# A change to a kernel

A Trainium2 kernel in raw Bass. Each change is traced through the code before it is run; then its result is given, and at the end why.

## The inputs

From the reference program:

~~~python
kernel_name = 'mk_vit_tower_cls_d2_tok_img1024_r4_108501'
~~~

The reference program's inputs, by name, type and shape:

~~~text
x: float32 [8, 1, 512, 256]
cls_tok: float32 [1, 1, 256]
L0_tok_w_qkv: float32 [768, 256]
L0_tok_b_qkv: float32 [768]
L0_tok_w_out: float32 [256, 256]
L0_tok_b_out: float32 [256]
L0_attn_W_alpha_w: float32 [256, 256]
L0_attn_W_alpha_b: float32 [256]
L0_attn_W_B_w: float32 [256, 256]
L0_attn_W_B_b: float32 [256]
L0_attn_W_C_w: float32 [256, 256]
L0_attn_W_C_b: float32 [256]
L0_attn_D_param: float32 [256]
L0_attn_ln_w: float32 [256]
L0_attn_ln_b: float32 [256]
L0_ffn_w1: float32 [1024, 256]
L0_ffn_conv_w: float32 [1024, 1, 3]
L0_ffn_conv_b: float32 [1024]
L0_ffn_w2: float32 [256, 1024]
L1_attn_W_in: float32 [1024, 256]
L1_attn_conv_w: float32 [512, 1, 4]
L1_attn_conv_b: float32 [512]
L1_attn_A_log: float32 [512, 16]
L1_attn_W_dt: float32 [512, 64]
L1_attn_b_dt: float32 [512]
L1_attn_W_B: float32 [16, 256]
L1_attn_W_C: float32 [16, 256]
L1_attn_W_out: float32 [256, 512]
L1_ffn_w_gate: float32 [1024, 256]
L1_ffn_w_up: float32 [1024, 256]
L1_ffn_w_down: float32 [256, 1024]
~~~

## The kernel

This version passes the check below. Parts that the changes do not touch are left out, as marked.

~~~python
from contextlib import ExitStack
import numpy as np
import concourse.bass as bass
from concourse import mybir
F32 = mybir.dt.float32
BF16 = mybir.dt.bfloat16
ALU = mybir.AluOpType
ACT = mybir.ActivationFunctionType
AX_X = mybir.AxisListType.X
RADD = bass.bass_isa.ReduceOp.add
B, S, D = 8, 512, 256
T = S + 1
P = 128
KT = D // P
H, HD = 16, 16
HG = 4
NG = H // HG
QT = S // P
HID = 1024
HT = HID // P
DI, NS, DTR = 512, 16, 64
DT = DI // P
PAIR = 2
# ... lines 24 to 29 left out
BANK = 512
ROWS_MAX = 6 * HD
KROWS = ROWS_MAX + 2
# ... lines 33 to 111 left out
FILLS = {}
for _i, _f in enumerate(plan_fills()):
    if _f:
        FILLS[_f] = (_i % 4, sum(1 for _s, _ in FILLS.values() if _s == _i % 4))
NFILL = [sum(1 for s, _ in FILLS.values() if s == k) for k in range(4)]
# ... lines 117 to 125 left out
def shift_places():
    todo = [(h, t) for h in range(HEADS) for t in range(QT)]
    at = {}
    for s in range(LAG_ST, STEPS):
        for t in range(QT):
# ... lines 131 to 135 left out
VALUES = {LAG_PV + HG * g + t: [(g, t)] for g in range(2, 5) for t in range(QT)}
VALUES.update({n + s: [(g, t) for t in ts] for g, s in ((0, 12), (1, 15)) for n, ts in enumerate(((0,), (1,), (2, 3)))})
VALUES.update({30: [(5, 0)], 31: [(5, 1)], 32: [(5, 2), (5, 3)], 34: [(6, t) for t in range(QT)],
               STEPS - 1: [(7, t) for t in range(QT)]})
# ... lines 140 to 145 stand in the diff
        for t in range(QT):
            if s < HEADS:
                u.append(("S", s, t))
            if t == M_TILE:
# ... lines 150 to 155 left out
def build(nc, x, w, scratch, out):
    with ExitStack() as ctx:
# ... lines 158 to 160 left out
        def signal(name):
            signals.append(ctx.enter_context(nc.semaphore(name)))
            return signals[-1]
# ... lines 164 to 175 left out
        sel = sb("sel", [96, 32], BF16)
        ones96 = sb("ones96", [96, P], BF16)
        bc0 = sb("bc0", [96, PAIR, 32], BF16)
        first = sb("first", [P, PAIR, 32])
        b0 = sb("b0", [P, PAIR, NS, DT])
# ... lines 181 to 184 left out
        ident = sb("ident", [P, P])
# ... lines 186 to 195 left out
        bcp = sb("bcp", [96, PAIR, T + 1], BF16)
        big = sb("big", [P, 2 * (2 * HT * T + 16)])
# ... lines 198 to 210 left out
        W8 = HT * T + 8
# ... lines 212 to 223 left out
        def big_un(p):
            o = p * 2 * W8
            return big[:, o:o + KT * T].rearrange("p (c t) -> p c t", c=KT)
        def big_sq(p):
            o = p * 2 * W8 + KT * T
            return big[:, o:o + KT * T].rearrange("p (c t) -> p c t", c=KT)
        def big4(p, n):
            o = p * 2 * W8 + 2 * KT * T + n * DT * T
            return big[:, o:o + DT * T].rearrange("p (c t) -> p c t", c=DT)
# ... lines 233 to 238 left out
        def mid4(p, n):
            o = p * 4 * DT * T + n * DT * T
            return mid[:, o:o + DT * T].rearrange("p (c t) -> p c t", c=DT)
# ... lines 242 to 244 left out
        def tap(c, k):
            o = 3 * PE_CONV.index(c) + k
            return onorm[:, :, :].rearrange("p g q -> p (g q)")[:, o * P:(o + 1) * P]
        W4 = DT * S
        def st(n, i):
            o = (0, 3)[n] * W4 + i % (3, 2)[n] * W4
            return big[:, o:o + W4].rearrange("p (c t) -> p c t", c=DT)
        def c_row(i):
            o = 5 * W4 + (i % 2) * S
            return big[:, o:o + S]
        def b_row(i):
# ... lines 256 to 262 stand in the diff
            o = s * 2 * BANK + BANK - SPLIT
            return psum[0:rows, o:o + T]
        def flat_slot(name, p):
            s, _ = FILLS[name, p]
            return psum[:, s * 2 * BANK:s * 2 * BANK + BANK]
        def chunk(name, p, c):
            s, _ = FILLS[name, p]
            bank = psum[:, s * 2 * BANK:s * 2 * BANK + len(CHUNKS) * P].rearrange("p (c m) -> p c m", m=P)
            return bank[:, c]
        def unit(key):
            b = UNITS[key] % 3
            return psum[:, b * BANK:(b + 1) * BANK]
        def normed(r):
            if r < NG:
                return onorm[:, r]
            return spare_v[r - 2] if r < NG + 2 else big[:, (r - NG - 2) * S:(r - NG - 1) * S]
        def st_unit(v):
            o = (4 + 2 * (v % 2)) * BANK
            return psum[:, o:o + 2 * BANK].rearrange("p (k q) -> p k q", k=2)
        pv_bank = psum[:, 3 * BANK:4 * BANK]
# ... lines 283 to 291 stand in the diff
        weights_in = ctx.enter_context(nc.semaphore("weights_in"))
        raw_in = ctx.enter_context(nc.semaphore("raw_in"))
        setup_pool = ctx.enter_context(nc.semaphore("setup_pool"))
        setup_dve = ctx.enter_context(nc.semaphore("setup_dve"))
        setup_act = ctx.enter_context(nc.semaphore("setup_act"))
# ... lines 297 to 299 left out
        full = [signal(f"slot{k}_full") for k in range(4)]
# ... lines 301 to 355 left out
        bc_split = signal("bc_split")
# ... lines 357 to 360 left out
        dt_ready = signal("dt_ready")
        dtx_ready = signal("dtx_ready")
        b_spread = signal("b_spread")
        c_spread = signal("c_spread")
# ... lines 365 to 370 stand in the diff
        b_copied = signal("b_copied")
        b_pool = signal("b_pool")
        tail_pool = signal("tail_pool")
        tail_dve = signal("tail_dve")
        y_tail = signal("y_tail")
        scanned = signal("scanned")
        hc_ready = signal("hc_ready")
        y_summed = signal("y_summed")
        gated = signal("gated")
# ... lines 380 to 413 left out
        readers = {}
        for p in range(PAIR):
            for k, name in enumerate(QK_ORDER):
                readers[name, p] = (qk_rest, 12 + k + 1 if p else 3 * k + 1)
            for q in (0, 2, 3, 4):
                readers[f"mean{q}", p] = (ln_centered, ln_of(q, p))
                readers[f"var{q}", p] = (ln_rstd, 2 * PAIR * max(q, 1) + (2 * p if q == 4 else p) + 1)
            for q in range(4):
                readers[f"T{q}", p] = (token_max, 2 * q_of(q, p))
                readers[f"I{q}", p] = (rows_copied, 2 * q_of(q, p) - 1)
                readers[f"S{q}", p] = (rows_copied, 2 * q_of(q, p))
            for c in range(2):
                readers[f"v{c}", p] = (v_ready, 2 * p + c + 1)
                readers[f"a{c}", p] = (alpha_ready, 2 * p + c + 1)
                readers[f"u{c}", p] = (u_ready, 2 * p + c + 1)
                readers[f"c{c}", p] = (h1_part, 2 * p + c + 1)
                readers[f"g{c}", p] = (res_scaled, 2 * p + c + 1)
                readers[f"y{c}", p] = (res_scaled, 2 * PAIR + 2 * p + c + 1)
                readers[f"w{c}", p] = (h3_ready, 3 * p + c + 2)
            for c in range(HT):
                if c in PE_CONV:
                    readers[f"v{c}c", p] = (f_silu, HT * p + c + 1)
                readers[f"f{c}", p] = (f_copied if c in POOL_F else f_dve, tile_count(POOL_F, p, c))
                readers[f"G{c}", p] = (g_copied if c in POOL_G else g_dve, tile_count(POOL_G, p, c))
                readers[f"U{c}", p] = (prod, HT * p + c + 1)
            for c in range(DT):
                readers[f"x{c}", p] = (m_tap, 3 * (DT * p + c) + 3)
# ... lines 441 to 447 stand in the diff
            eng.wait_ge(full[s], n + 1)
        block = ctx.enter_context(nc.Block())
        @block.sync
        def _(sp):
# ... lines 452 to 454 left out
            for n, (_, name) in enumerate(raw_w):
                v = w[name].rearrange("(k p) c -> p k c", p=P)
                sp.dma_start(big[:, n * raw_n:(n + 1) * raw_n].rearrange("p (k c) -> p k c", k=v.shape[1]),
# ... lines 458 to 466 left out
            def turn(i, last):
# ... lines 468 to 496 left out
                def stack_max(m):
                    h0, n = MAX_GROUPS[m]
                    sp.wait_ge(unit_free, UNITS["M", m] + 1)
                    for c in range(2):
                        sp.dma_start(q_stack[ROWS_MAX + c:ROWS_MAX + c + 1, h0 % H:h0 % H + n, :],
                                     nm_rows[0:QT * n, c, :]).then_inc(nm_stacked, 16)
# ... lines 503 to 533 left out
        def _(pe):
# ... lines 535 to 537 left out
            def turn_products(i):
# ... lines 539 to 543 left out
                def fill(name, p, products, rows=P):
                    slot_free(name, p)
                    o = slot(name, p, rows)
                    for a, b in ((0, SPLIT), (SPLIT, T)):
                        for n, (lhs, rhs) in enumerate(products):
                            mm = nc.tensor.matmul(o[:, a:b], lhs, rhs[:, a:b], start=(n == 0),
# ... lines 550 to 557 left out
                def convolve(p, c):
                    slot_free(f"v{c}c", p)
                    o, f = slot(f"v{c}c", p), padded(p, c)
                    for a, b in ((0, SPLIT), (SPLIT, T)):
                        for k in range(3):
                            mm = nc.tensor.matmul(o[:, a:b], tap(c, k), f[:, a + k:b + k], start=(k == 0), stop=(k == 2))
# ... lines 564 to 578 left out
                def token_maxima(q, pairs=range(PAIR)):
                    for p in pairs:
# ... lines 581 to 589 left out
                        for c, (t0, n) in enumerate(CHUNKS):
                            mm = nc.tensor.transpose(chunk(f"T{q}", p, c)[0:n, :], mid1(p, 6)[:, t0:t0 + n], ident[:, :])
                        mm.then_inc(full[FILLS[f"T{q}", p][0]], 1)
                def token_rows(q, pairs=range(PAIR)):
                    for p in pairs:
                        if f"I{q}_{p}" in WARM:
                            warm(f"I{q}", p, WARM[f"I{q}_{p}"])
                        for name, which, step in (("I", 2, q_inverse(q, p)), ("S", 3, q_step(q, p, Q_STEPS[q]))):
# ... lines 598 to 600 left out
                            for c, (t0, n) in enumerate(CHUNKS):
                                mm = nc.tensor.matmul(o[:, t0:t0 + n], tok[0:n, p, which, c:c + 1].broadcast_to([n, P]),
                                                      ident[0:n, 0:n], start=True, stop=True)
                            mm.then_inc(full[FILLS[f"{name}{q}", p][0]], 1)
                def down_project(f, name, wt):
                    for p in range(PAIR):
                        for c in range(KT):
                            slot_free(f"{name}{c}", p)
                        for tiles in (range(DVE_TILES), range(DVE_TILES, HT)):
# ... lines 610 to 613 left out
                            for c in range(KT):
                                o = slot(f"{name}{c}", p)
                                for a, b in ((0, SPLIT), (SPLIT, T)):
                                    for k in tiles:
                                        mm = nc.tensor.matmul(o[:, a:b], wt[:, k, c * P:(c + 1) * P],
# ... lines 619 to 622 left out
                def heads_product(name, p):
                    slot_free(name, p)
                    wt, c = (wq if name[0] == "q" else wk), int(name[1])
                    for k in range(KT):
                        mm = nc.tensor.matmul(flat_slot(name, p), wt[:, k, c * P:(c + 1) * P], xin[:, p, k],
                                              start=(k == 0), stop=(k == KT - 1))
                    mm.then_inc(full[FILLS[name, p][0]], 1)
                def v_product(p, c):
                    slot_free(f"v{c}", p)
                    o = flat_slot(f"v{c}", p).rearrange("p (t e) -> p t e", t=2)
                    for t in range(2):
                        q0 = (2 * c + t) * P
                        for k in range(KT):
                            mm = nc.tensor.matmul(o[:, t], xin[:, p, k, q0:q0 + P], wv[:, k],
# ... lines 637 to 646 left out
                    nc.tensor.matmul(unit(("S", h, t)), q_stack[0:ROWS_MAX, h % H, t * P:(t + 1) * P],
                                                  k_stack[0:ROWS_MAX, h % H, :], start=True, stop=True).then_inc(
                                                      unit_full, 1)
                def shifted(h, t):
# ... lines 651 to 658 left out
                    mm = nc.tensor.matmul(st_unit(v)[:, t % 2], k_stack[0:KROWS, h % H, t * P:(t + 1) * P],
# ... lines 660 to 662 left out
                def values(g, t):
# ... lines 664 to 667 left out
                    for j in range(HG):
                        mm = nc.tensor.matmul(pv_bank[32 * j:32 * j + 32, :], vaug[:, g // NG, t, HG * (g % NG) + j],
# ... lines 670 to 672 left out
                def project_group(p, c, g):
                    mm = nc.tensor.matmul(unit(("O", p, c)), wo[:, g, c * P:(c + 1) * P], normed(NG * p + g),
# ... lines 675 to 677 left out
                for s in range(STEPS):
                    for t in range(QT):
# ... lines 680 to 686 left out
                        if t == M_TILE:
                            for m, (h0, n) in enumerate(MAX_GROUPS):
                                if s == h0 + n:
                                    unit_ready(("M", m))
                                    pe.wait_ge(unit_free, UNITS["S", s - 1, QT - 1] + 1)
                                    nc.tensor.transpose(unit(("M", m))[0:QT * n, 0:P], negmax[:, m % 2, 0:QT * n],
                                                        ident[:, :]).then_inc(unit_full, 1)
# ... lines 694 to 762 left out
                        pe.wait_ge(ln_normed, q_of(3, p))
                    fill("bc", p, [(wbc[:, k], big_un(p)[:, k]) for k in range(KT)], rows=96)
                step_products(1)
                inputs("x", wx, 0)
# ... lines 767 to 774 stand in the diff
                pe.wait_ge(z_silu, DT * PAIR)
                pe.wait_ge(bc_split, 6 * PAIR)
                def spread_row(k, r, o):
                    return nc.tensor.matmul(o, sel[:, r:r + 1].broadcast_to([96, P]), bcp[:, k // NS, 1:T],
                                            start=True, stop=True)
                def spread_b(k):
                    if k:
                        pe.wait_ge(b_copied, k)
                    spread_row(k, k % NS, b_psum).then_inc(b_spread, 1)
                def spread_c(k):
                    if k:
# ... lines 786 to 801 stand in the diff
                        for k in range(DT):
                            mm = nc.tensor.matmul(c_psum[:, PAIR * c:PAIR * c + PAIR], wout[:, k, c * P:(c + 1) * P],
                                                  y0[:, k, :], start=(k == 0), stop=(k == DT - 1))
                    mm.then_inc(w_first_full, 1)
                def project(o, p, c):
                    for k in range(DT):
                        mm = nc.tensor.matmul(o, wout[:, k, c * P:(c + 1) * P], mid4(p, 0)[:, k, 1:T],
                                              start=(k == 0), stop=(k == DT - 1))
                    return mm
                spread_b(0)
                project_first()
                spread_b(1)
                spread_c(0)
# ... lines 815 to 822 stand in the diff
                            pe.wait_ge(w_copied, 1)
                        else:
                            pe.wait_ge(b_copied, NS * PAIR)
# ... lines 826 to 832 stand in the diff
                    else:
                        pe.wait_ge(tail_dve, c - TAIL_DVE + 1)
                    nc.tensor.matmul(y_psum[:, c], ident[:, :], st(1, PAIR * NS - 1)[:, c], start=False,
                                     stop=True).then_inc(y_tail, 1)
# ... lines 837 to 842 left out
                def project_last(c):
                    slot_free(f"w{c}", 1)
                    project(flat_slot(f"w{c}", 1), 1, c).then_inc(full[FILLS[f"w{c}", 1][0]], 1)
                pe.wait_ge(scanned, DT * NS * PAIR)
                mean4(0)
                pe.wait_ge(c_copied, NS * PAIR)
                pe.wait_ge(tail_dve, DT - TAIL_DVE)
                pe.wait_ge(gated, PAIR * DT)
# ... lines 851 to 873 left out
                for s in range(4):
                    pe.wait_ge(full[s], NFILL[s])
                pe.drain().then_inc(pe_done, 1)
            def first_products(turn):
# ... lines 878 to 880 left out
                for name in QK_ORDER:
                    wt, c = (wq if name[0] == "q" else wk), int(name[1])
                    for k in range(KT):
                        mm = nc.tensor.matmul(flat_slot(name, 0), wt[:, k, c * P:(c + 1) * P], xin[:, 0, k],
                                              start=(k == 0), stop=(k == KT - 1))
                    mm.then_inc(full[FILLS[name, 0][0]], 1)
# ... lines 887 to 892 left out
        def _(act):
            def run(o, a, func, **kw):
                return nc.scalar.activation(o, a, func, **kw)
# ... lines 896 to 899 left out
            run(aneg[:, :], vec[:, VEC["alog"]:VEC["alog"] + DT * NS], ACT.Exp).then_inc(setup_act, 1)
            act.wait_ge(setup_dve, SETUP_DVE)
            with act.Fori(0, TURNS) as i:
                act.wait_ge(turn_start, i + 1)
                act.nop(nofuse=True)
                def copy_rows(q, pairs=range(PAIR)):
                    for p in pairs:
                        for n, name in enumerate(("I", "S")):
                            wait_full(act, f"{name}{q}", p)
                            run(mid1(p, 8 + n), slot(f"{name}{q}", p), ACT.Copy).then_inc(rows_copied, 1)
                def round_last(q, p):
                    o, y = mid_bf(p, 5, HT)[:, DVE_TILES:], big8(p, 0)[:, DVE_TILES:]
                    act.wait_ge(pool_scaled, PAIR * (q // 2) + p + 1)
                    run(y, y, ACT.Identity, bias=round_bias[:, 0:1]).then_inc(q_lifted, 1)
                    act.wait_ge(q_lifted, PAIR * (q // 2) + p + 1)
                    run(o, y, ACT.Identity, bias=round_bias[:, 1:2]).then_inc(q_ready, 1)
# ... lines 916 to 943 left out
                def exponentials(h, u):
# ... lines 945 to 950 left out
                    run(probs[:, h // HG % 2, h % HG, 2 * u:2 * u + 2], st_unit(v), ACT.Exp,
                        scale=HD ** -0.5).then_inc(probs_ready, 1)
# ... lines 953 to 957 left out
                def invert_sums(r):
# ... lines 959 to 961 left out
                    run(normed(r), normed(r), ACT.Exp, scale=-1.0).then_inc(l_inverse, 1)
# ... lines 963 to 975 left out
                for p in range(PAIR):
                    act.wait_ge(ln_normed, q_of(0, p))
                    for c in range(KT):
                        run(mid2(p, 1)[:, c], mid2(p, 1)[:, c], ACT.Identity, bias=col("lnb", c),
                                      scale=col("lnw", c)).then_inc(affine, 1)
                act.wait_ge(pads, 4)
                for p in range(PAIR):
                    for c in range(KT):
                        wait_full(act, f"a{c}", p)
                        run(mid2(p, 3)[:, c, 1:T], slot(f"a{c}", p)[:, 1:T], ACT.Sigmoid, bias=col("ba", c)).then_inc(
                            alpha_ready, 1)
                    for c in range(KT):
                        wait_full(act, f"u{c}", p)
                        run(mid2(p, 4)[:, c], slot(f"u{c}", p), ACT.Identity, bias=col("bB", c)).then_inc(u_ready, 1)
# ... lines 990 to 993 left out
                for s in range(PAIR * HT + 5):
                    p, c = divmod(s, HT)
                    if s < PAIR * HT and c in POOL_F:
                        wait_full(act, f"f{c}", p)
                        run(big8(p, 0)[:, c], slot(f"f{c}", p), ACT.Copy).then_inc(f_copied, 1)
                    p, c = divmod(s - 2, HT)
                    if 0 <= p < PAIR and c not in PE_CONV:
                        act.wait_ge(f_pool if c in POOL_F else f_dve, tile_count(POOL_F, p, c))
                        run(big8(p, 1)[:, c], big8(p, 0)[:, c], ACT.Identity, bias=col("cb", c),
                                     scale=col("cw", 3 * c + 1)).then_inc(f_mid, 1)
                    p, c = divmod(s - 5, HT)
                    if 0 <= p < PAIR and c in PE_CONV:
                        wait_full(act, f"v{c}c", p)
                        run(big8(p, 1)[:, c], slot(f"v{c}c", p), ACT.Silu, bias=col("cb", c)).then_inc(f_silu, 1)
                    elif 0 <= p < PAIR:
                        act.wait_ge(f_tap2, tile_count(PE_CONV, p, c))
                        run(big8(p, 1)[:, c], big8(p, 1)[:, c], ACT.Silu).then_inc(f_silu, 1)
# ... lines 1011 to 1015 left out
                def step_inputs(p):
                    for c in range(DT):
                        wait_full(act, f"d{c}", p)
                        run(mid4(p, 2)[:, c], slot(f"d{c}", p), ACT.Identity, bias=col("bdt", c)).then_inc(sp_pre, 1)
                def absolute(p):
                    act.wait_ge(sp_pre, DT * (p + 1))
                    run(mid4(p, 3), mid4(p, 2), ACT.Abs).then_inc(sp_act, 1)
                def exponential(p):
                    act.wait_ge(sp_act, 3 * p + 1)
                    run(mid4(p, 3), mid4(p, 3), ACT.Exp, scale=-1.0).then_inc(sp_act, 1)
                def logarithm(p):
                    act.wait_ge(sp_act, 3 * p + 2)
                    run(big4(p, 0), mid4(p, 3), ACT.Ln, bias=1.0).then_inc(sp_act, 1)
                def first_tap(p, c):
                    wait_full(act, f"x{c}", p)
                    run(mid4(p, 0)[:, c], slot(f"x{c}", p), ACT.Identity, bias=col("mb", c),
                                  scale=col("mw", 4 * c + 3)).then_inc(m_tap0, 1)
                def silu(p, c):
                    act.wait_ge(m_tap, 3 * (DT * p + c) + 3)
                    run(mid4(p, 0)[:, c], mid4(p, 0)[:, c], ACT.Silu).then_inc(m_silu, 1)
                def silu_z(p, c):
                    wait_full(act, f"z{c}", p)
                    run(mid4(p, 1)[:, c], slot(f"z{c}", p), ACT.Silu).then_inc(z_silu, 1)
# ... lines 1039 to 1045 left out
                first_tap(0, 1)
                first_tap(0, 2)
                exponential(1)
                first_tap(0, 3)
# ... lines 1050 to 1055 stand in the diff
                    first_tap(1, c)
                    silu(0, c)
                for c in range(DT):
                    silu_z(0, c)
# ... lines 1060 to 1064 left out
                act.wait_ge(bc_split, 6 * PAIR)
                act.wait_ge(z_silu, DT * PAIR)
                def copy_b(k):
                    if k >= 2:
# ... lines 1069 to 1074 stand in the diff
                        for c in range(DT):
                            j = DT * k + c
# ... lines 1077 to 1085 stand in the diff
                                    copy_b(0)
                                    act.wait_ge(w_first_full, 1)
                                    run(wy0[:, :], c_psum[:, 0:PAIR * KT], ACT.Copy).then_inc(w_first, 1)
                                if k >= 2:
                                    act.wait_ge(hc_ready, k - 1)
                                act.wait_ge(c_spread, k + 1)
# ... lines 1092 to 1097 stand in the diff
                def rstd4(p):
                    wait_full(act, "var4", p)
                    run(mid1(p, 14), slot("var4", p), ACT.Ln, bias=eps[:, 0:1]).then_inc(ln_rstd, 1)
                    act.wait_ge(ln_rstd, 8 * PAIR + 2 * p + 1)
                    run(mid1(p, 14), mid1(p, 14), ACT.Exp, scale=-0.5).then_inc(ln_rstd, 1)
# ... lines 1103 to 1108 left out
                for s in range(PAIR * HT + 5):
# ... lines 1110 to 1114 left out
                    if s < PAIR * HT and c in POOL_G:
                        wait_full(act, f"G{c}", p)
                        run(big8(p, 0)[:, c], slot(f"G{c}", p), ACT.Copy).then_inc(g_copied, 1)
                    p, c = divmod(s - 2, HT)
                    if 0 <= p < PAIR:
                        act.wait_ge(g_pool if c in POOL_G else g_dve, tile_count(POOL_G, p, c))
                        run(big8(p, 0)[:, c], big8(p, 0)[:, c], ACT.Silu).then_inc(g_silu, 1)
                    p, c = divmod(s - 5, HT)
                    if 0 <= p < PAIR:
# ... lines 1124 to 1126 left out
                        run(mid1(p, 4 + c % 2) if c else mid1(p, 6), big8(p, 1)[:, c], ACT.Abs).then_inc(prod_abs, 1)
# ... lines 1128 to 1134 left out
        def _(dve):
# ... lines 1136 to 1180 left out
            with dve.Fori(0, TURNS) as i:
# ... lines 1182 to 1211 left out
                def scales(q, p):
                    wait_full(dve, f"T{q}", p)
                    m, step, inv, scale, up = (tok[:, p, k] for k in range(5))
# ... lines 1215 to 1290 left out
                    V.tensor_reduce(negmax[:, m % 2, k:k + 1], unit(("S", h, t)), AX_X, ALU.max,
                                    negate=True).then_inc(unit_free, 1)
# ... lines 1293 to 1456 left out
                dve.wait_ge(bc_split, 6 * PAIR)
                V.tensor_tensor(bc0[:, :, :], sel[:, :].unsqueeze(1).broadcast_to([96, PAIR, 32]),
                                bcp[:, :, 0:1].broadcast_to([96, PAIR, 32]), ALU.mult).then_inc(bc_first, 1)
# ... lines 1460 to 1467 left out
                dve.wait_ge(first_copied, 1)
                for p in range(PAIR):
                    V.tensor_tensor(bxc0[:, p], first[:, p, 0:NS], first[:, p, NS:2 * NS], ALU.mult).then_inc(
# ... lines 1471 to 1480 left out
                for p in range(PAIR):
                    V.tensor_tensor(b0[:, p], dx0[:, p].unsqueeze(1).broadcast_to([P, NS, DT]),
                                    first[:, p, 0:NS].unsqueeze(2).broadcast_to([P, NS, DT]), ALU.mult).then_inc(
                                        first_state, 1)
                def spread(k):
                    dve.wait_ge(b_spread, k + 1)
                    if k >= 3:
                        dve.wait_ge(hc_ready, k - 2)
                    m = b_dve(k)
                    dve.wait_ge(dtx_ready, k // NS + 1)
                    V.tensor_tensor(st(0, k)[:, 0:m], mid4(k // NS, 3)[:, 0:m, 1:T],
                                    b_psum.unsqueeze(1).broadcast_to([P, m, S]), ALU.mult).then_inc(b_used, 1)
                def gate(c):
                    dve.wait_ge(y_summed, NS)
                    V.tensor_tensor(mid4(0, 0)[:, c, 1:T], y_psum[:, c], mid4(0, 1)[:, c, 1:T],
                                    ALU.mult).then_inc(gated, 1)
# ... lines 1497 to 1502 left out
                def finish_scan():
                    k = PAIR * NS - 1
                    dve.wait_ge(c_copied, k + 1)
                    dve.wait_ge(y_summed, k - 1)
                    for c in range(TAIL_DVE, DT):
                        dve.wait_ge(scanned, DT * k + c + 1)
                        V.tensor_tensor(st(1, k)[:, c], st(0, k)[:, c], c_psum, ALU.mult).then_inc(tail_dve, 1)
# ... lines 1510 to 1515 left out
                    for n, c in enumerate(TAIL_ORDER):
                        dve.wait_ge(y_tail, n + 1)
                        V.tensor_tensor(mid4(PAIR - 1, 0)[:, c, 1:T], y_psum[:, c], mid4(PAIR - 1, 1)[:, c, 1:T],
                                        ALU.mult).then_inc(gated, 1)
                dve.wait_ge(z_silu, DT * PAIR)
                for p in range(PAIR):
                    V.scalar_tensor_tensor(out=y0[:, :, p], in0=dx0[:, p], scalar=s0[:, p:p + 1],
                                           in1=mid4(p, 1)[:, :, 0], op0=ALU.mult, op1=ALU.mult).then_inc(first_state, 1)
                dve.wait_ge(first_state, PAIR + 6)
                spread(0)
                for k in range(PAIR * NS):
                    p, n = divmod(k, NS)
                    if k and k + 1 < PAIR * NS:
                        spread(k + 1)
                    dve.wait_ge(b_used, k + 1)
                    for c in range(DT):
# ... lines 1532 to 1538 stand in the diff
                        if k == NS + 1:
                            gate(c)
                finish_scan()
                def centre4(p):
                    wait_full(dve, "mean4", p)
# ... lines 1544 to 1553 left out
                add_output(1, 0, flat_slot("w0", 1))
                normalise4(0)
                wait_full(dve, "w1", 1)
                add_output(1, 1, flat_slot("w1", 1))
# ... lines 1558 to 1561 left out
                for s in range(PAIR * HT + 6):
# ... lines 1563 to 1569 left out
                    if s < PAIR * HT and c not in POOL_G:
                        dve.wait_ge(rows_copied, 2 * q_of(2, p))
                        wait_full(dve, f"G{c}", p)
                        V.tensor_tensor(big8(p, 0)[:, c], slot(f"G{c}", p), mid1(p, 9), ALU.mult).then_inc(g_dve, 1)
# ... lines 1574 to 1591 left out
        def _(pool):
            G = nc.gpsimd
            G.memset(ident[:, :], 0.0).then_inc(setup_pool, 1)
            G.memset(sel[:, :], 0.0).then_inc(setup_pool, 1)
# ... lines 1596 to 1603 left out
            G.partition_all_reduce(wtot[:, :], wsum[:, :], P, RADD).then_inc(setup_pool, 1)
            pool.wait_ge(setup_dve, SETUP_DVE)
            with pool.Fori(0, TURNS) as i:
# ... lines 1607 to 1609 left out
                G.memset(k_stack[ROWS_MAX:KROWS, :, :], 1.0).then_inc(pads, 1)
                pool.wait_ge(pads, 1)
                G.memset(vaug[:, :, :, :, HD:32].rearrange("p b k h e -> p (b k h) e"), 1.0).then_inc(pads, 1)
                for k, c in enumerate(QK_PLACE):
                    pool.wait_ge(qk_mid, k + 1)
                    G.tensor_tensor(parts[1][:, 2, c], qkf[:, 1, c], parts[1][:, 1, c], ALU.subtract).then_inc(qk_low, 1)
                for g in range(DVE_NORM):
                    pool.wait_ge(l_inverse, 2 * g + 2)
                    r = normed(g)
                    G.tensor_tensor(lsum[:, :], lsum[:, :], r, ALU.mult).then_inc(o_steps, 1)
                    pool.wait_ge(o_steps, 3 * g + 1)
                    G.tensor_scalar(lsum[:, :], lsum[:, :], -1.0, 2.0, ALU.mult, ALU.add).then_inc(o_steps, 1)
                    G.tensor_tensor(r, osb[:, :], r, ALU.mult).then_inc(o_steps, 1)
                    pool.wait_ge(o_steps, 3 * g + 3)
                    G.tensor_tensor(r, r, lsum[:, :], ALU.mult).then_inc(o_normed, 1)
                for p in range(PAIR):
                    if p == 0:
                        pool.wait_ge(pv_done, NGRP)
                    G.memset(mid2(p, 3)[:, :, 0:1], 0.0).then_inc(pads, 1)
                pool.wait_ge(unit_full, UNITS["O", PAIR - 1, 1] + 1)
                for c in PE_CONV:
                    for k in range(3):
                        G.tensor_scalar(tap(c, k), ident[:, :], col("cw", 3 * c + k), 0.0, ALU.mult, ALU.add).then_inc(
                            taps_ready, 1)
                for p in range(PAIR):
                    for columns in pad_columns(p):
                        G.memset(columns, 0.0).then_inc(taps_ready, 1)
                for p in range(PAIR):
                    pool.wait_ge(rows_copied, 2 * q_of(0, p))
                    for c in POOL_F:
                        pool.wait_ge(f_copied, tile_count(POOL_F, p, c))
                        G.tensor_tensor(big8(p, 0)[:, c], big8(p, 0)[:, c], mid1(p, 9), ALU.mult).then_inc(f_pool, 1)
                for p in range(PAIR):
                    pool.wait_ge(rows_copied, 2 * q_of(1, p) - 1)
                    G.tensor_tensor(
                        big8(p, 0)[:, DVE_TILES:], big8(p, 1)[:, DVE_TILES:],
                        mid1(p, 8).unsqueeze(1).broadcast_to([P, HT - DVE_TILES, T]), ALU.mult).then_inc(pool_scaled, 1)
                for p in range(PAIR):
                    e, u1 = mid4(p, 3), big4(p, 1)
                    pool.wait_ge(sp_round, p + 1)
                    G.tensor_tensor(u1, e, u1, ALU.subtract).then_inc(sp_sum, 1)
                    pool.wait_ge(sp_act, 3 * p + 3)
                    pool.wait_ge(sp_sum, 2 * p + 1)
                    G.tensor_tensor(u1, big4(p, 0), u1, ALU.add).then_inc(sp_sum, 1)
                for p in range(PAIR):
                    pool.wait_ge(dt_ready, p + 1)
                    pool.wait_ge(m_silu, DT * (p + 1))
                    G.tensor_tensor(mid4(p, 3), mid4(p, 2), mid4(p, 0), ALU.mult).then_inc(dtx_ready, 1)
                def spread_pool(k):
                    m = b_dve(k)
# ... lines 1660 to 1667 stand in the diff
                for k in range(PAIR * NS - 1):
                    pool.wait_ge(scanned, DT * (k + 1))
                    pool.wait_ge(c_copied, k + 1)
                    if k >= 2:
                        pool.wait_ge(y_summed, k - 1)
                    G.tensor_tensor(st(1, k), st(0, k), c_row(k).unsqueeze(1).broadcast_to([P, DT, S]), ALU.mult).then_inc(
                        hc_ready, 1)
# ... lines 1675 to 1677 left out
                pool.wait_ge(c_copied, k + 1)
                pool.wait_ge(y_summed, k - 1)
                for c in range(TAIL_DVE):
                    pool.wait_ge(scanned, DT * k + c + 1)
                    G.tensor_tensor(st(1, k)[:, c], st(0, k)[:, c], c_row(k), ALU.mult).then_inc(tail_pool, 1)
                for p in range(PAIR):
                    pool.wait_ge(rows_copied, 2 * q_of(2, p))
                    for c in POOL_G:
                        pool.wait_ge(g_copied, tile_count(POOL_G, p, c))
                        G.tensor_tensor(big8(p, 0)[:, c], big8(p, 0)[:, c], mid1(p, 9), ALU.mult).then_inc(g_pool, 1)
                for p in range(PAIR):
                    pool.wait_ge(rows_copied, 2 * q_of(3, p) - 1)
                    G.tensor_tensor(
                        big8(p, 0)[:, DVE_TILES:], big8(p, 1)[:, DVE_TILES:],
                        mid1(p, 8).unsqueeze(1).broadcast_to([P, HT - DVE_TILES, T]), ALU.mult).then_inc(pool_scaled, 1)
# ... lines 1693 to 1747 left out
~~~

## The check

Each version is built for the chip and then run in the instruction-level simulator with its race detector on. The run must end, and the outputs must be finite and agree with the reference within bounds. A version can fail by a data race, a semaphore race, a deadlock, NaN or inf, wrong values, a read of memory that it has not written, or a refusal by the build. The simulator fills memory that was never written with NaN and refuses most reads of bytes that still belong to an earlier tile. The race detector takes semaphore waits and drains, with what follows from them, as order. Queue order serves between TensorE's matmuls and transposes, except in the row-tile case below; on another engine it does not order a compute instruction's write after an earlier compute instruction's read, whatever the distance. It also counts as data races, when nothing orders them, two engines on one PSUM bank and 32-partition quadrant, reads included; two matmuls from different row tiles of one tiling mode into one bank and quadrant; and two Pool instructions in which different Q7 cores both read or both write the same 16 partitions, the cores being counted from each operand's start partition. A wait on an engine's compute instruction covers its earlier compute instructions. Most reads of SBUF or PSUM bytes last written under another tensor's name are refused, padding included.

## Change 1, to the kernel above

~~~diff
--- before.py
+++ after.py
@@ -140,6 +140,10 @@
 V_LAST = {g: s for s, done in VALUES.items() for g, t in done if t == QT - 1}
 TAIL_DVE = 2
 TAIL_ORDER = (2, 0, 3, 1)
+def by_pe(k):
+    return k % NS > 1 and k < PAIR * NS - 1
+PE_STEPS = [k for k in range(PAIR * NS) if by_pe(k)]
+IN_BANKS = [DT * k + c for k in range(PAIR * NS) for c in range(DT) if not (by_pe(k) and c == DT - 1)]
 def plan_units():
     u = []
     for s in range(STEPS):
@@ -256,7 +260,19 @@
             o = 5 * W4 + 2 * S + (i % 2) * S
             return big[:, o:o + S]
         def b_dve(k):
-            return DT - 1 - k % 2
+            return DT - 2 if by_pe(k) else DT - 1 - k % 2
+        def b_end(k):
+            return DT - 1 if by_pe(k) else DT
+        o_pe = 2 * W8 + 2 * KT * T + 2 * DT * T
+        def dtx_t(p):
+            return big[:, o_pe + p * S:o_pe + (p + 1) * S].rearrange("p (q m) -> p q m", q=QT)
+        b_t = big[:, o_pe + 2 * S:o_pe + 2 * S + PAIR * QT * NS].rearrange("p (b q n) -> p b q n", b=PAIR, q=QT)
+        def diagonal(k):
+            o = (o_pe + 2 * S + PAIR * QT * NS, 6 * W4)[k % 2]
+            return big[:, o:o + S].rearrange("p (q m) -> p q m", q=QT)
+        def decay_pe(k):
+            o = 6 * W4 + (1 + k % 2) * S
+            return big[:, o:o + S]
         psum = ctx.enter_context(nc.psum_tensor("psum", [P, 8 * BANK], F32))
         def slot(name, p, rows=P):
             s, _ = FILLS[name, p]
@@ -283,9 +299,12 @@
         y_psum = psum[:, 0:4 * BANK].rearrange("p (c t) -> p c t", c=DT)
         c_psum = psum[:, 6 * BANK:7 * BANK]
         b_psum = psum[:, 7 * BANK:8 * BANK]
+        c_parts = c_psum.rearrange("p (q m) -> p q m", q=QT)
         def a_psum(j):
-            o = (4 + j % 2) * BANK
+            o = (4 + IN_BANKS.index(j) % 2) * BANK
             return psum[:, o:o + BANK]
+        def decays(j):
+            return a_psum(j) if j in IN_BANKS else decay_pe(j // DT)
         turn_start = ctx.enter_context(nc.semaphore("turn_start"))
         pe_done, act_done, dve_done, pool_done = (
             ctx.enter_context(nc.semaphore(f"{n}_done")) for n in ("pe", "act", "dve", "pool"))
@@ -365,6 +384,11 @@
         bc_first = signal("bc_first")
         first_copied = signal("first_copied")
         first_state = signal("first_state")
+        b_turned = signal("b_turned")
+        dtx_full = signal("dtx_full")
+        dtx_turned = signal("dtx_turned")
+        diagonals = signal("diagonals")
+        bx_full = signal("bx_full")
         decay = signal("decay")
         c_copied = signal("c_copied")
         b_used = signal("b_used")
@@ -441,7 +465,7 @@
                 readers[f"z{c}", p] = (z_silu, DT * p + c + 1)
                 readers[f"d{c}", p] = (sp_pre, DT * p + c + 1)
             readers["bc", p] = (bc_split, 6 * p + 2)
-        readers["first", 0] = (first_copied, 1)
+        readers["first", 0] = (b_turned, 1)
         in_slot = {place: key for key, place in FILLS.items()}
         def wait_full(eng, name, p):
             s, n = FILLS[name, p]
@@ -767,8 +791,14 @@
                 slot_free("first", 0)
                 pe.wait_ge(bc_first, 1)
                 nc.tensor.matmul(flat_slot("first", 0)[:, 0:PAIR * 32], ones96[:, :],
-                                 bc0[:, :, :].rearrange("p b r -> p (b r)"),
-                                 start=True, stop=True).then_inc(full[FILLS["first", 0][0]], 1)
+                                 bc0[:, :, :].rearrange("p b r -> p (b r)"), start=True, stop=True)
+                pe.wait_ge(bc_split, 6 * PAIR)
+                for p in range(PAIR):
+                    for q in range(QT):
+                        o = PAIR * 32 + (QT * p + q) * NS
+                        mm = nc.tensor.matmul(flat_slot("first", 0)[:, o:o + NS], bcp[:, p, 1 + q * P:1 + (q + 1) * P],
+                                              sel[:, 0:NS], start=True, stop=True)
+                mm.then_inc(full[FILLS["first", 0][0]], 1)
                 inputs("x", wx, 1)
                 for p in range(PAIR):
                     inputs("z", wz, p)
@@ -786,16 +816,33 @@
                         pe.wait_ge(c_copied, k)
                     else:
                         pe.wait_ge(w_first, 1)
+                    if k and by_pe(k - 1):
+                        pe.wait_ge(scanned, DT * k)
+                    if k % NS == 2:
+                        pe.wait_ge(dtx_turned, k // NS + 1)
                     spread_row(k, NS + k % NS, c_psum).then_inc(c_spread, 1)
-                def add_y(k):
+                def add_y(k, c):
                     n = k % NS
-                    pe.wait_ge(hc_ready, k + 1)
-                    for c in range(DT):
-                        if n == 0 and k:
-                            pe.wait_ge(gated, c + 1)
-                        mm = nc.tensor.matmul(y_psum[:, c], ident[:, :], st(1, k)[:, c], start=(n == 0),
-                                              stop=(n == NS - 1))
-                    mm.then_inc(y_summed, 1)
+                    if c == 0:
+                        pe.wait_ge(hc_ready, k + 1)
+                    if n == 0 and k:
+                        pe.wait_ge(gated, c + 1)
+                    mm = nc.tensor.matmul(y_psum[:, c], ident[:, :], st(1, k)[:, c], start=(n == 0), stop=(n == NS - 1))
+                    if c == DT - 1:
+                        mm.then_inc(y_summed, 1)
+                def turn_dtx(p, k):
+                    pe.wait_ge(c_copied, k + 1)
+                    pe.wait_ge(dtx_ready, p + 1)
+                    for q in range(QT):
+                        mm = nc.tensor.transpose(c_parts[:, q], mid4(p, 3)[:, DT - 1, 1 + q * P:1 + (q + 1) * P],
+                                                 ident[:, :])
+                    mm.then_inc(dtx_full, 1)
+                def multiply_b(k):
+                    pe.wait_ge(c_copied, k + 1)
+                    pe.wait_ge(diagonals, QT * (PE_STEPS.index(k) + 1))
+                    for q in range(QT):
+                        mm = nc.tensor.matmul(c_parts[:, q], dtx_t(k // NS)[:, q], diagonal(k)[:, q], start=True, stop=True)
+                    mm.then_inc(bx_full, 1)
                 def project_first():
                     pe.wait_ge(first_state, PAIR + 6)
                     for c in range(KT):
@@ -815,8 +862,8 @@
                 for k in range(PAIR * NS):
                     if k + 2 < PAIR * NS:
                         spread_b(k + 2)
-                    if k + 1 < PAIR * NS:
-                        spread_c(k + 1)
+                    if k % NS == 1:
+                        turn_dtx(k // NS, k)
                     if k >= PAIR * NS - 2:
                         c = k - (PAIR * NS - 2)
                         if c:
@@ -826,7 +873,16 @@
                             pe.wait_ge(gated, DT)
                         project(b_psum, 0, c).then_inc(w_full, 1)
                     if k:
-                        add_y(k - 1)
+                        add_y(k - 1, 0)
+                    if k + 1 < PAIR * NS:
+                        spread_c(k + 1)
+                    if k:
+                        add_y(k - 1, 1)
+                        add_y(k - 1, 2)
+                    if by_pe(k + 1):
+                        multiply_b(k + 1)
+                    if k:
+                        add_y(k - 1, 3)
                 for n, c in enumerate(TAIL_ORDER):
                     if c < TAIL_DVE:
                         pe.wait_ge(tail_pool, c + 1)
@@ -1050,6 +1106,8 @@
                 wait_full(act, "first", 0)
                 run(first[:, :, :].rearrange("p b r -> p (b r)"), flat_slot("first", 0)[:, 0:PAIR * 32],
                     ACT.Copy).then_inc(first_copied, 1)
+                run(b_t.rearrange("p b q n -> p (b q n)"),
+                    flat_slot("first", 0)[:, PAIR * 32:PAIR * 32 + PAIR * QT * NS], ACT.Copy).then_inc(b_turned, 1)
                 logarithm(1)
                 nc.scalar.preload_act_table(ACT.Silu)
                 for c in range(DT):
@@ -1069,6 +1127,13 @@
                         act.wait_ge(b_pool, k - 1)
                     act.wait_ge(b_used, k + 1)
                     run(b_row(k), b_psum, ACT.Copy).then_inc(b_copied, 1)
+                def make_diagonal(k):
+                    if k - 2 in PE_STEPS:
+                        act.wait_ge(bx_full, PE_STEPS.index(k - 2) + 1)
+                    for q in range(QT):
+                        run(diagonal(k)[:, q], ident[:, :], ACT.Identity,
+                            scale=b_t[:, k // NS, q, k % NS:k % NS + 1]).then_inc(diagonals, 1)
+                act.wait_ge(b_turned, 1)
                 for p in range(PAIR):
                     for n in range(NS):
                         k = NS * p + n
@@ -1077,9 +1142,13 @@
                             if k == PAIR * NS - 1 and c == DT - 1:
                                 act.wait_ge(w_full, 1)
                                 run(mid1(0, 10)[:, 1:T], b_psum, ACT.Copy).then_inc(w_copied, 1)
-                            if j >= 2:
-                                act.wait_ge(scanned, j - 1)
-                            run(a_psum(j), mid4(p, 2)[:, c, 1:T], ACT.Exp,
+                            if j in IN_BANKS:
+                                r = IN_BANKS.index(j)
+                                if r >= 2:
+                                    act.wait_ge(scanned, IN_BANKS[r - 2] + 1)
+                            elif k - 2 in PE_STEPS:
+                                act.wait_ge(scanned, DT * (k - 1))
+                            run(decays(j), mid4(p, 2)[:, c, 1:T], ACT.Exp,
                                          scale=aneg[:, c * NS + n:c * NS + n + 1]).then_inc(decay, 1)
                             if c == 1:
                                 if k == 0:
@@ -1092,6 +1161,11 @@
                                 run(c_row(k), c_psum, ACT.Copy).then_inc(c_copied, 1)
                             if c == (1 if k else 2) and k + 1 < PAIR * NS:
                                 copy_b(k + 1)
+                            if c == 2 and n == 1:
+                                act.wait_ge(dtx_full, p + 1)
+                                run(dtx_t(p), c_parts, ACT.Copy).then_inc(dtx_turned, 1)
+                        if by_pe(k + 1):
+                            make_diagonal(k + 1)
                 def squares4(p):
                     act.wait_ge(ln_centered, ln_of(4, p))
                     run(mid2(p, 2), mid2(p, 0), ACT.Square).then_inc(ln_squared, 1)
@@ -1532,7 +1606,11 @@
                         dve.wait_ge(decay, DT * k + c + 1)
                         if c == b_dve(k):
                             dve.wait_ge(b_pool, k + 1)
-                        V.tensor_tensor_scan(st(0, k)[:, c], a_psum(DT * k + c), st(0, k)[:, c], b0[:, p, n, c:c + 1],
+                        bx = st(0, k)[:, c]
+                        if c >= b_end(k):
+                            dve.wait_ge(bx_full, PE_STEPS.index(k) + 1)
+                            bx = c_psum
+                        V.tensor_tensor_scan(st(0, k)[:, c], decays(DT * k + c), bx, b0[:, p, n, c:c + 1],
                                              ALU.mult, ALU.add).then_inc(scanned, 1)
                         if k == 0 and c == 1:
                             spread(1)
@@ -1660,8 +1738,8 @@
                     if k >= 3:
                         pool.wait_ge(hc_ready, k - 2)
                     pool.wait_ge(b_copied, k + 1)
-                    G.tensor_tensor(st(0, k)[:, m:DT], mid4(k // NS, 3)[:, m:DT, 1:T],
-                                    b_row(k).unsqueeze(1).broadcast_to([P, DT - m, S]), ALU.mult).then_inc(b_pool, 1)
+                    G.tensor_tensor(st(0, k)[:, m:b_end(k)], mid4(k // NS, 3)[:, m:b_end(k), 1:T],
+                                    b_row(k).unsqueeze(1).broadcast_to([P, b_end(k) - m, S]), ALU.mult).then_inc(b_pool, 1)
                 pool.wait_ge(dtx_ready, PAIR)
                 spread_pool(0)
                 spread_pool(1)
~~~

### Trace

1. Hunks in order.
 - `by_pe`, `PE_STEPS` and `IN_BANKS`: steps 2..15 and 18..30 move tile 3 of B·dtx to TensorE.
 - `b_dve`, `b_end`, and new views in `big`: `dtx_t`, `b_t`, `diagonal`, `decay_pe`.
 - `c_parts` (bank 6); `a_psum` is indexed through `IN_BANKS` (banks 4, 5); `decays`.
 - Five semaphores; `readers["first", 0]` becomes `b_turned`.
 - PE "first" fill: eight more matmuls, columns 64..191.
 - `spread_c` gains waits; `add_y` is split by tile; `turn_dtx` and `multiply_b` are new; the PE loop is reordered.
 - ACT: `b_t` copy, `make_diagonal`, new decay waits, `dtx_t` copy.
 - DVE: the scan takes `bx` from `c_psum`. Pool: range `m:b_end(k)`.

2. Space in `big`, in fp32 elements. W8 = 8·513+8 = 4112, and the size is 2·(8208+16) = 16448. W4 = 2048. `st` ends at 10240, `c_row` at 11264, `b_row` at 12288. The odd diagonal is 12288..12799; `decay_pe` is 12800..13823. `o_pe` = 8224+2052+2052·... with 2·KT·T = 2052 and 2·DT·T = 4104, giving 14380. `dtx_t` is 14380..15403, `b_t` 15404..15531, the even diagonal 15532..16043. All lie inside 16448 and are mutually disjoint.

3. Do earlier owners of those bytes still live? `big4(1,0)` covers 10276..12327 and `big4(1,1)` covers 12328..14379, so the odd diagonal and `decay_pe` touch them. Their last printed readers are Pool's softplus operations and the hidden step before `dt_ready`; Pool then passes `dtx_ready` PAIR before `spread_pool(0)`. The first writes there are `decay_pe(2)` and `diagonal(3)` during ACT step 2, behind `scanned` values that follow `b_pool`. That chain orders them. `b_t` and the even diagonal lie above 14380, in the old `big8(1,1)`; no printed line of this phase uses that range. Lines that might use a third `big4` are left out.

4. The "first" fill. lhsT is `bcp[:, p, 1+128q : 129+128q]` [96,128] and rhs is `sel[:, 0:16]` [96,16], both bf16; output is [128,16]. Columns 64 + 8·16 = 192 ≤ 512. Each matmul starts and stops, on disjoint columns. `bc_first` already follows `bc_split` 12 on DVE, so the added wait cannot block. ACT reads 0:64 and then 64:192 before `b_turned`, which now frees the slot. `act.wait_ge(b_turned, 1)` covers the pointer-scale read on the same engine.

5. Algebra. `b_t[m,p,q,n]` is B at token 1+128q+m, the three bf16 parts summed by `sel`. Each `diagonal` chunk is ident scaled per partition. `dtx_t` chunks are [token, channel]; as lhsT they give out[channel, token] = dtx·B, which is the former product for tile 3. K and M are 128, N is 128, output fp32, four chunks in one bank.

6. Does bank 6 stay ordered? Step 2: PE iteration 1 runs `turn_dtx(0,1)` after `c_copied` 2 and `dtx_ready` 1. ACT copies at k=1, c=2 after `dtx_full` 1. `spread_c(2)` waits `c_copied` 2 and `dtx_turned` 1. `multiply_b(2)` waits `c_copied` 3 and `diagonals` 4. DVE scan (2,3) waits `bx_full` 1. `spread_c(3)` waits `scanned` 12, exactly the count after scan (2,3). ACT's next read follows `c_spread` 4. At 16, `spread_c(16)` waits 64; at 31 it waits 124, the count after scan (30,3). No two engines meet in the bank.

7. Decay banks. Steps 2 and 3 give `IN_BANKS` …8,9,10,12,13,14. For j=12 the wait is `scanned` ≥ 10, the scan that read the same bank. `decay_pe(k)` reuses k−2: the wait DT·(k−1) equals the index of (k−2,3) plus one. At k=18 no explicit wait is taken, but the last use was k=14 and ACT has already waited for scans of step 17. Closed at both wraps.

8. Diagonals. `make_diagonal(4)` waits `bx_full` 1, the multiply of step 2. At 18 the previous even use is 14, whose `bx_full` preceded scan (14,3), which ACT has passed through `scanned`. Count: four increments a step, and `QT * (index + 1)` matches. ACT's k=30 asks `by_pe(31)`, false; k=31 asks `by_pe(32)`, false.

9. Deadlock, middle trip k. `multiply_b(k+1)` waits `c_copied` k+2. ACT k+1 at c=1 needs `hc_ready` k and `c_spread` k+2. The latter is issued earlier in PE iteration k and needs `scanned` 4(k+1), so scan (k,3), whose `bx_full` came from iteration k−1 and whose decay ACT emits in step k. `hc_ready` k is Pool's hc(k−1), needing `y_summed` k−2, finished in iteration k−2. Holding back `add_y(k-1, 3)` therefore blocks none of these.

10. Pair change, iteration 17. `turn_dtx(1,17)` needs `c_copied` 18, served by `spread_c(17)` from iteration 16. `add_y(16, c)` needs `gated` c+1, given after scans (17,c) by `gate(c)`, which needs `y_summed` 16, finished in iteration 16. `spread_c(18)` needs `dtx_turned` 2, and ACT is at k=17, c=2 with its scan wait satisfiable. `multiply_b(18)` needs ACT k=18: decays wait scans (17,2) and (17,3), neither depending on `add_y(16, 3)`. No cycle.

11. Tail. Iteration 30 needs `b_copied` 32, from `copy_b(31)` in ACT k=30, whose `b_spread` 32 came in iteration 29. `spread_c(31)` gets 124 scans. ACT k=31, c=3 waits `w_full` 1 from iteration 30; PE iteration 31 waits `w_copied` 1 afterwards. Progress holds.

12. Operands. The scan of tile 3 takes `decay_pe` from SBUF and `c_psum` from PSUM: one PSUM tensor, as the Trainium skill's PSUM page permits at most one. Other scans keep PSUM plus SBUF. Pool touches only SBUF; for k=2 its range is 2:3, DVE's 0:2, and scan c=2 waits `b_pool`. `st(0,k)[:,3]` is overwritten only after DVE's `hc_ready` k−2 wait, covering hc(k−3).

13. Nothing printed fails. The riskiest access is `multiply_b` writing bank 6 between ACT's C copy and DVE's scan, closed by `c_copied` k+1 and by `pe.wait_ge(scanned, DT * k)` in `spread_c`. The remaining doubt is an unseen user of `big` above 14380. The forecast is a pass.

Verdict before the run: it passes the check (chance of passing: 80 in 100).

### Result

The version passed the check. It also gave the right result on a Trainium2 chip.

## Why change 1 passed

A near version deadlocked:

~~~text
DeadlockException: Deadlock detected!
simulate(): machine quiescent with 9 timeline(s) still parked — deadlock:
  Core 0: ACT waits for PE, PE waits for ACT.
  The program has branches, so an instruction said to be still to come may never run.
  Core 0: ACT is stuck at I-5519 (Activation, kernel.py:951): dtx_full (Sem191) is 0 and must be >= 1. PE I-1852 (Matmult, kernel.py:837) would add 1, but comes 5 instructions after I-1846, where PE is stuck; 3 more instructions would add to it.
[cut]
~~~

From that version to this one:

~~~diff
--- before.py
+++ after.py
@@ -1160,9 +1160,9 @@
                                 act.wait_ge(c_spread, k + 1)
                                 run(c_row(k), c_psum, ACT.Copy).then_inc(c_copied, 1)
-                                if n == 1:
-                                    act.wait_ge(dtx_full, p + 1)
-                                    run(dtx_t(p), c_parts, ACT.Copy).then_inc(dtx_turned, 1)
                             if c == (1 if k else 2) and k + 1 < PAIR * NS:
                                 copy_b(k + 1)
+                            if c == 2 and n == 1:
+                                act.wait_ge(dtx_full, p + 1)
+                                run(dtx_t(p), c_parts, ACT.Copy).then_inc(dtx_turned, 1)
                         if by_pe(k + 1):
                             make_diagonal(k + 1)
~~~

The place where this could most easily have broken is the order of `copy_b(2)` and the wait on `dtx_full` in ACT's step k=1. PE iteration 1 issues `spread_b(3)` before `turn_dtx(0, 1)`. `spread_b(3)` contains `pe.wait_ge(b_copied, k)`, so it needs `b_copied` 3, the increment of `copy_b(2)`. Only after that can PE issue the transposes that raise `dtx_full`.

The near version put `act.wait_ge(dtx_full, p + 1)` at c == 1, ahead of `copy_b(k + 1)`. ACT then waited for `turn_dtx` while PE waited for the copy behind that wait. The message shows ACT stuck with `dtx_full` at 0, needing 1, and PE parked before the instruction that adds it. PE's own wait is cut off; it is likely `b_copied` 3.

Here `copy_b(2)` runs at c == 1 and `if c == 2 and n == 1:` guards the wait, so PE passes `spread_b(3)`. At k=17, `copy_b(18)` likewise gives `b_copied` 19 before the second wait. The deciding rule comes from the code: each queue issues in order, so the copy PE needs must stand before ACT's wait on PE. The pass on the chip is a given result; the near version on a chip is not run.

The trace in hindsight. The forecast was right. No single step decided it. Steps 9 to 11 cleared the cycles through `hc_ready`, `gated` and the tail correctly, and steps 6 and 10 placed the copy at c=2. None set `spread_b(k + 2)` against `turn_dtx` at k=1 or 17, where `b_copied` must reach 3 and 19; step 11 treats `b_copied` only for iteration 30. The riskiest place named in step 13, bank 6, is really ordered, but it is not where the near version broke. Step 3 rested on left-out lines: the name `big8(1,1)` is a guess, and so is the absence of unseen users of that range. The passing check finds no conflict there.

To carry over. When a change adds a two-way handoff between TensorE and ScalarE inside a software-pipelined loop, list every wait TensorE meets before its half, the look-ahead ones included, and check that ScalarE issues what satisfies them before its new wait, at the first trip and at the pair change.
